# A change to a kernel

A Trainium2 kernel in raw Bass for eight cores. Each change is traced through the code before it is run; then its result is given, and at the end why.

## The inputs

The reference program's inputs, by name, type and shape, before any split over the cores:

~~~text
L0_attn_hidden_states: float32 [1, 2048, 128]
L0_attn_Wq: float32 [128, 128]
L0_attn_bq: float32 [128]
L0_attn_Wk: float32 [128, 128]
L0_attn_bk: float32 [128]
L0_attn_Wv: float32 [128, 128]
L0_attn_bv: float32 [128]
L0_attn_Wo: float32 [128, 128]
L0_attn_bo: float32 [128]
L0_attn_rel_W: float32 [3, 256]
L0_attn_rel_b: float32 [3]
L0_attn_logical_bias: float32 [16, 3]
L0_attn_gate_W: float32 [16, 128]
L0_attn_gate_b: float32 [16]
L0_ffn_Wr1: float32 [128, 64]
L0_ffn_br1: float32 [64]
L0_ffn_ln_scale: float32 [64]
L0_ffn_ln_bias: float32 [64]
L0_ffn_Wr2: float32 [64, 8]
L0_ffn_br2: float32 [8]
L0_ffn_W1: float32 [8, 128, 1024]
L0_ffn_b1: float32 [8, 1024]
L0_ffn_W2: float32 [8, 512, 128]
L0_ffn_b2: float32 [8, 128]
~~~

## The kernel

This version passes the check below. Parts that the changes do not touch are left out, as marked.

~~~python
from contextlib import ExitStack
import concourse.bass as bass
from concourse import mybir
F32 = mybir.dt.float32
F16 = mybir.dt.float16
I32 = mybir.dt.int32
ALU = mybir.AluOpType
ACT = mybir.ActivationFunctionType
AX_X = mybir.AxisListType.X
P = 128
NCORES = 8
S, D = 2048, 128
H, HD = 16, 8
T = S // P
OWN = S // NCORES
QT = OWN // P
NS = 512
FC = S // NS
CT = NS // P
GROUPS, SIDES, GH = 4, 2, 2
SIDE = P // SIDES
PIECE = GH * HD
LOW_QUERIES, SHIFT_ROW, LOW_KEYS = PIECE, 2 * PIECE, 3 * PIECE
SHIFT_UNIT = 32.0
UQ = P // GH
UNITS = OWN // UQ
STEPS = UNITS * T
PAIRS = GROUPS * FC
# ... lines 29 to 34 stand in the diff
JC = CW // P
CAP = 2.0 ** 62
VG, VH = 4, 2
VP = H // VH
VW = VH * HD + 1
E, F = 8, 512
FT = F // P
R1 = 64
# ... lines 43 to 50 left out
LATER = [("wvT", D), ("woT", GH * D), ("bv", VP * HD), ("bo", D), ("diag", IB), ("wr1", R1), ("br1", R1), ("lns", R1), ("lnb", R1),
         ("wr2", E), ("br2", E), ("b2", D), ("before", E * E), ("b1", E * 2 * FT)]
AT, n = {}, 0
for _name, _w in FIRST + LATER:
    AT[_name] = slice(n, n + _w)
# ... lines 56 to 59 left out
def build(nc, x, consts, w1, w2, out):
    a_dram = nc.dram_tensor("a_parts", [2, OWN, 4, H], F16, kind="Internal").ap()
    p_dram = nc.dram_tensor("p_parts", [QT * HALVES, P, 4, CW], F16, kind="Internal").ap()
    ctx = ExitStack()
    with ctx:
        def sb(name, shape, dt, c=ctx):
            return c.enter_context(nc.sbuf_tensor(name, shape, dt))
        def sem(name, c=ctx):
            return c.enter_context(nc.semaphore(name))
# ... lines 69 to 83 left out
        layer(nc, sb, sem, locals())
# ... lines 85 to 103 left out
def variance_and_bits(nc, dve, done, eps, g, t):
    variance_with_eps(nc, done, eps, g, slice(t, t + 1))
# ... lines 106 to 112 left out
def improve_root(nc, dve, done, g, t):
    for i in range(ROOT_TURNS):
        newton_root(nc, dve, done, g, slice(t, t + 1), 3 * i)
# ... lines 116 to 127 left out
def layer(nc, sb, sem, g):
# ... lines 129 to 131 left out
    p_dram, a_dram, w1, w2, out = g["p_dram"], g["a_dram"], g["w1"], g["w2"], g["out"]
    with ExitStack() as ctx:
# ... lines 134 to 142 left out
        qum = sb("qum", [P, GROUPS, OWN], F16, ctx)
        qud = sb("qud", [P, GROUPS, OWN], F16, ctx)
        qb = sb("qb", [P, UNITS, GROUPS, GH, UQ], F16, ctx)
# ... lines 146 to 152 left out
        turn = sb("turn", [P, QT, 4], F32, ctx)
        gates = sb("gates", [P, QT * H + UNITS * HPS], F32, ctx)
        gate = gates[:, 0:QT * H].rearrange("p (t h) -> p t h", t=QT)
# ... lines 156 to 158 left out
        gparts = sb("gparts", [P, 2, QT, 2, 2, H], F16, ctx)
        ast = sb("ast", [P, QT * BLOCKS, H], F16, ctx)
        diag = sb("diag", [P, IB], F16, ctx)
        acur = sb("acur", [P, QT, BLOCKS * H, IB], F16, ctx)
        ex = sb("ex", [P, QT, 2, 2, NS], F32, ctx)
        prob = sb("prob", [P, QT, HALVES, 2, CW], F32, ctx)
# ... lines 165 to 167 left out
        stacks = {(0, 0): pst[:, 0], (0, 1): pst[:, 1], (1, 0): pst2, (1, 1): pst[:, 0]}
# ... lines 169 to 184 left out
        lgt = sb("lgt", [P, QT, E], F32, ctx)
        pairs = sb("pairs", [P, E, E], F32, ctx)
        same = sb("same", [P, E, E], F32, ctx)
        chosen = sb("chosen", [P, QT, E], F32, ctx)
        row = sb("row", [P, QT], F32, ctx)
        apart = sb("apart", [P, QT, E], F32, ctx)
        wts = sb("wts", [P, QT, E], F32, ctx)
        down_wts = sb("down_wts", [P, QT, E], F32, ctx)
        wtT = sb("wtT", [E, QT, P], F32, ctx)
        b1s = sb("b1s", [P, E, 2 * FT], F32, ctx)
        G = sb("G", [P, PACE, P], F32, ctx)
        hid = sb("hid", [P, 2, FT, P], F32, ctx)
        w1p = prob[:, :, :, :, :].rearrange("p t c r k -> p (t c r k)").bitcast(F16).rearrange(
            "p (e a n) -> p e a n", e=E, a=2)
# ... lines 199 to 205 stand in the diff
                 "w1_in0", "w1_in1", "w2_in", "w_sc", "w_hi", "w_lo", "b1_sc", "xn2", "xt2_ps", "xt2", "x_hi", "x_lo", "h_ps",
                 "gelu_exp", "hT_ps", "hT", "l_ps", "sig", "wd", "wT_ps", "wT", "b2_ps", "b2_in", "x2ps", "x1ps", "gl", "hd",
                 "yps", "acc", "out"]
        s = {name: sem("a_" + name, ctx) for name in names}
        for c in range(FC):
            s[f"x{c}"] = sem(f"a_x{c}", ctx)
# ... lines 212 to 218 stand in the diff
            for name in ("ag", "rs", "h", "hrs", "hg", "r", "w"):
# ... lines 220 to 226 stand in the diff
        OWN_QUERIES = (1, 2)
        NATURAL = 3
        BUSY_BANKS = (7, 3)
        ROUTE = (6, 7)
        X2_BANKS, X1_BANKS = (0, 2, 4), (1, 3, 5)
        SUM_BANK = 6
        HIDDEN = QT * E * FT
# ... lines 234 to 236 left out
        def cols(c):
            return slice(c * NS, (c + 1) * NS)
        def unit(n):
            return divmod(n, P // UQ)
        def relation_sums(t, c):
            half, at = divmod(c, FC // HALVES)
            return prob[:, t, half, :, at * NS:(at + 1) * NS]
        def hidden(n):
            rest, ft = divmod(n, FT)
            t, e = divmod(rest, E)
            return t, e, ft, rest
        def half_of(t, c):
            return t * HALVES + c
        def parts_of(t, c):
            return pp[:, half_of(t, c) % 2].rearrange("p (r n) k -> p r n k", n=2)
        with nc.Block() as block:
            @block.sync
            def _(sp):
                xv = x_view(g["x"])
                for c in range(FC):
                    sp.dma_start(xs[:, CT * c:CT * (c + 1), :], xv[:, CT * c:CT * (c + 1), :]).then_inc(s[f"x{c}"], 16)
                sp.dma_start(cst[:, N_FIRST:], g["consts"][:, N_FIRST:]).then_inc(s["later"], 16)
                def stack_keys(half):
                    sp.wait_ge(s["kl"], 2 * (half + 1))
                    here = slice(half * CW, (half + 1) * CW)
                    for first, part in ((0, kh), (LOW_QUERIES, kh), (LOW_KEYS, kl)):
                        for v in range(SIDES):
                            sp.dma_start(kst[v * SIDE + first:v * SIDE + first + PIECE, :, here],
                                         part[v * SIDE:(v + 1) * SIDE, here]).then_inc(s[f"k_in{half}"], 16)
                def stack_probabilities(t, c):
                    k = half_of(t, c)
                    sp.wait_ge(s["hi"], 2 * (k + 1))
                    sp.wait_ge(s["lo"], 2 * (k + 1))
                    if (t, c) == (0, 1):
                        for half in range(HALVES):
                            sp.wait_ge(s[f"k_in{half}"], K_INS)
                    if (t, c) == (1, 0):
                        sp.wait_ge(s["sum0"], FC)
                        sp.wait_ge(s["sum1"], FC)
                    if (t, c) == (1, 1):
                        sp.wait_ge(s["scores"], T + JC)
                    for w in range(P // UQ):
                        mine = slice(w * UQ, (w + 1) * UQ)
# ... lines 280 to 292 stand in the diff
                for z in range(2):
                    sp.dma_start(a_dram[z].rearrange("(t p) a h -> p t (a h)", p=P),
# ... lines 295 to 305 stand in the diff
                    elif e == 1:
                        sp.wait_ge(s["kc"], FC)
                        sp.wait_ge(s["v_ps"], FC)
# ... lines 309 to 324 stand in the diff
                for t in range(QT):
                    sp.wait_ge(s["acc"], E * (t + 1))
                    sp.dma_start(out[t * P:(t + 1) * P, :], xs[:, t, :]).then_inc(s["out"], 16)
                sp.wait_ge(s["out"], 16 * QT)
            @block.gpsimd
            def _(pool):
                nc.gpsimd.memset(ones[:, :], 1.0).then_inc(s["w_small"], 1)
# ... lines 332 to 335 left out
                pool.wait_ge(s["first"], 16)
                nc.gpsimd.tensor_tensor(wnat[:, 0:2], C("relI")[:, 0:2], C("relI")[:, 2:3].to_broadcast([P, 2]),
                                        ALU.subtract).then_inc(s["w_nat"], 1)
                nc.gpsimd.tensor_copy(wnat[:, 2:], C("gateT")).then_inc(s["w_nat"], 1)
                nc.gpsimd.tensor_tensor(drb[:, :], C("relb")[:, 0:2], C("relb")[:, 2:3].to_broadcast([P, 2]),
                                        ALU.subtract).then_inc(s["w_nat"], 1)
# ... lines 342 to 348 left out
                for r in range(3):
                    nc.gpsimd.tensor_scalar(dJb[:, r, :], ones[:, :], dJ[:, r:r + 1], 1.0, ALU.mult,
                                            ALU.mult).then_inc(s["w_rel"], 1)
                nc.gpsimd.tensor_scalar(wqs[:, :, :].rearrange("p g n -> p (g n)"), C("wqS"), QSCALE, 1.0,
                                        ALU.mult, ALU.mult).then_inc(s["w_q"], 1)
                nc.gpsimd.tensor_scalar(bqs[:, :], C("bqS"), QSCALE, 1.0, ALU.mult, ALU.mult).then_inc(s["w_q"], 1)
                nc.gpsimd.tensor_copy(zm[:, :], C("zmask")).then_inc(s["w_q"], 1)
# ... lines 356 to 361 stand in the diff
                    t, w = unit(n)
                    blocks = slice(n * UB, (n + 1) * UB)
                    rows = slice(w * UB * H, (w + 1) * UB * H)
                    nc.gpsimd.tensor_tensor(
                        acur[:, t, rows, :],
                        ast[:, blocks, :].rearrange("p b (h a) -> p (b h) a", a=1).to_broadcast([P, UB * H, IB]),
                        diag[:, :].rearrange("p (a i) -> p a i", a=1).to_broadcast([P, UB * H, IB]),
# ... lines 369 to 376 left out
                def lows(t, c, first=0, classes=2):
                    end = first + classes
                    pool.wait_ge(s["hi"], 2 * half_of(t, c) + end)
                    a = parts_of(t, c)
                    nc.gpsimd.tensor_tensor(a[:, first:end, 1, :], prob[:, t, c, first:end, :], a[:, first:end, 0, :],
                                            ALU.subtract).then_inc(s["lo"], classes)
                def highs(t, c):
                    for w in range(P // UQ):
                        pool.wait_ge(s[f"p_out{w}"], 16 * (c + 1))
                    for r in range(2):
                        pool.wait_ge(s["prob"], 2 * half_of(t, c) + r + 1)
                        nc.gpsimd.tensor_copy(parts_of(t, c)[:, r, 0, :], prob[:, t, c, r, :]).then_inc(s["hi"], 1)
                def queries(n):
                    full = [P, GROUPS, GH, UQ]
                    mine = qud[:, :, n * UQ:(n + 1) * UQ]
                    nc.gpsimd.tensor_tensor(qb[:, n], mine.rearrange("p g (a i) -> p g a i", a=1).to_broadcast(full),
                                            zm[:, :].rearrange("p (a z b) -> p a z b", a=1, b=1).to_broadcast(full),
                                            ALU.mult).then_inc(s["qb"], 1)
                pool.wait_ge(s["qud"], GROUPS)
# ... lines 396 to 399 left out
                for c in range(FC // HALVES, FC):
                    sums(0, c)
                pool.wait_ge(s["a_in"], 16 * 2 * SIDES)
# ... lines 403 to 411 left out
                    queries(n)
                    diagonal(n)
                nc.gpsimd.tensor_tensor(xs[:, 0:QT, :], xs[:, 0:QT, :],
                                        C("bo").rearrange("p (a d) -> p a d", a=1).to_broadcast([P, QT, D]),
                                        ALU.add).then_inc(s["bo"], 1)
                b1 = C("b1").rearrange("p (e n) -> p e n", e=E)
                nc.gpsimd.tensor_copy(b1s[:, :, FT:], b1[:, :, FT:]).then_inc(s["b1_sc"], 1)
# ... lines 419 to 425 stand in the diff
                    pool.wait_ge(s["w_hi"], e + 1)
# ... lines 427 to 442 stand in the diff
            @block.scalar
            def _(act):
                act.dma_start(cst[:, 0:N_FIRST], g["consts"][:, 0:N_FIRST]).then_inc(s["first"], 16)
                act.preload_act_table_set("natural_log_exp_and_others")
                def root(c):
                    rough_root(nc, act, s["rs"], g, slice(CT * c, CT * (c + 1)), ROOT_STEPS * c)
                def tokens(c):
# ... lines 450 to 454 left out
                def high_queries():
                    act.wait_ge(s["w_q"], 4)
                    for gr in range(GROUPS):
                        act.wait_ge(s["q_ps"], gr // 2 * 2 + 2)
                        nc.scalar.activation(qum[:, gr, :], banks[OWN_QUERIES[gr // 2]][:, gr % 2 * OWN:(gr % 2 + 1) * OWN],
                                             ACT.Identity, bias=bqm[:, gr:gr + 1], scale=C("qmask")).then_inc(s["qum"], 1)
                def relation_exps(c, t):
                    act.wait_ge(s["turn"], 3)
                    if c >= 2:
                        act.wait_ge(s[f"sum{t}"], c - 1)
                    for e in range(4):
# ... lines 466 to 468 left out
                        nc.scalar.activation(to, banks[row % 4], ACT.Exp, bias=turn[:, t, e:e + 1],
                                             scale=1.0 if e == 2 else -1.0).then_inc(s["ex"], 1)
                def logarithm(t, c, r):
                    act.wait_ge(s[f"sum{t}"], (c + 1) * FC // HALVES)
                    a = prob[:, t, c, r, :]
                    nc.scalar.activation(a, a, ACT.Ln, bias=1.0).then_inc(s["ln"], 1)
                def probability(t, c, r):
                    act.wait_ge(s["ln"], 2 * half_of(t, c) + r + 1)
                    a = prob[:, t, c, r, :]
                    nc.scalar.activation(a, a, ACT.Exp, scale=-1.0).then_inc(s["prob"], 1)
# ... lines 479 to 482 left out
                def highs(c, r):
                    act.wait_ge(s["prob"], 2 * half_of(0, c) + r + 1)
                    nc.scalar.copy(parts_of(0, c)[:, r, 0, :], prob[:, 0, c, r, :]).then_inc(s["hi"], 1)
# ... lines 486 to 499 left out
                act.wait_ge(s["nat"], 3)
                nc.scalar.activation(gates[:, :], gates[:, :], ACT.Exp, scale=-1.0).then_inc(s["gexp"], 1)
# ... lines 502 to 509 left out
                for r in range(2):
                    highs(0, r)
# ... lines 512 to 520 left out
                highs(1, 0)
                def shift_rows(n):
                    act.wait_ge(s["sh_ps"], n + 1)
                    act.wait_ge(s["qb"], n + 1)
                    row = SIDE + SHIFT_ROW
                    nc.scalar.copy(qb[row:row + GH, n].rearrange("p g z i -> p (g z i)"),
# ... lines 527 to 537 left out
                def copy_transposed(n):
# ... lines 539 to 542 left out
                    nc.scalar.copy(attT[:, :, w * UQ:(w + 1) * UQ],
# ... lines 544 to 562 left out
                    nc.scalar.activation(apart[:, t, :], apart[:, t, :], f, scale=scale).then_inc(s["sig"], 1)
                def gelu(n):
                    t, e, ft, _ = hidden(n)
                    act.wait_ge(s["x2ps"], n + 1)
                    if n == 0:
                        act.wait_ge(s["b1_sc"], 2)
                    if n >= PACE:
                        act.wait_ge(s["hd"], n - PACE + 1)
# ... lines 571 to 576 stand in the diff
                               ROUTE_AT["copy_hidden"]: (copy_hidden, 0), ROUTE_AT["sigmoid"]: (sigmoid, 0)})
                for k in range(STEPS):
                    n, j = divmod(k, T)
                    exps(k)
                    if n > 0 and j == 0:
                        copy_outputs(n - 1)
                    if n > 0 and j == OUT_TRANSPOSE_AT - 1:
# ... lines 584 to 598 left out
            @block.vector
            def _(dve):
                def statistics(c):
# ... lines 602 to 611 left out
                    return slice(CT * c, CT * (c + 1))
# ... lines 613 to 617 left out
                def root(c):
                    newton_root(nc, dve, s["rs"], g, slice(CT * c, CT * (c + 1)), ROOT_STEPS * c)
# ... lines 620 to 634 left out
                dve.wait_ge(s["nat_ps"], 1)
                dve.wait_ge(s["w_nat"], 3)
                nat = banks[NATURAL][:, 0:QT * (2 + H)].rearrange("p (t n) -> p t n", t=QT)
                nc.vector.tensor_tensor(alpha[:, :, :], nat[:, :, 0:2],
                                        drb[:, :].rearrange("p (a n) -> p a n", a=1).to_broadcast([P, QT, 2]),
                                        ALU.add).then_inc(s["nat"], 1)
                nc.vector.tensor_tensor(gate, nat[:, :, 2:],
                                        C("gateb").rearrange("p (a n) -> p a n", a=1).to_broadcast([P, QT, H]),
                                        ALU.add).then_inc(s["nat"], 1)
                nat2 = banks[NATURAL][:, P:P + UNITS * HPS].rearrange("p (n h) -> p n h", n=UNITS)
                nc.vector.tensor_tensor(gate2, nat2,
                                        C("gateb2").rearrange("p (a n) -> p a n", a=1).to_broadcast([P, UNITS, HPS]),
                                        ALU.add).then_inc(s["nat"], 1)
                dve.wait_ge(s["nat"], 1)
                nc.vector.tensor_scalar(turn[:, :, 0:2], alpha[:, :, :], -1.0, None, ALU.mult).then_inc(s["turn"], 1)
                nc.vector.tensor_tensor(turn[:, :, 2], alpha[:, :, 1], alpha[:, :, 0], ALU.subtract).then_inc(s["turn"], 1)
                nc.vector.tensor_tensor(turn[:, :, 3], alpha[:, :, 0], alpha[:, :, 1], ALU.subtract).then_inc(s["turn"], 1)
                for gr in range(GROUPS):
                    dve.wait_ge(s["qum"], gr // 2 * 2 + 2)
                    nc.vector.scalar_tensor_tensor(qud[:, gr, :], banks[OWN_QUERIES[gr // 2]][:, gr % 2 * OWN:(gr % 2 + 1) * OWN],
                                                   bqs[:, gr:gr + 1], qum[:, gr, :], ALU.add,
                                                   ALU.subtract).then_inc(s["qud"], 1)
                low_keys(1)
                dve.wait_ge(s["gexp"], 1)
                nc.vector.tensor_scalar(gates[:, :], gates[:, :], 1.0, None, ALU.add).then_inc(s["gate"], 1)
                dve.wait_ge(s["gate"], 1)
                nc.vector.reciprocal(gates[:, :], gates[:, :]).then_inc(s["gate"], 1)
                dve.wait_ge(s["w_small"], 4)
                nc.vector.scalar_tensor_tensor(dL[:, 2, :], dL[:, 0, :], 0.0, dL[:, 1, :], ALU.max, ALU.max).then_inc(s["gate"], 1)
                dve.wait_ge(s["gate"], 3)
                for r in range(2):
                    nc.vector.tensor_tensor(gated[:, :, r, :], gate, dL[:, r:r + 1, 0:H].to_broadcast([P, QT, H]),
                                            ALU.mult).then_inc(s["gate"], 1)
                nc.vector.scalar_tensor_tensor(gtop[:, :, :], gate2, 1.0 / SHIFT_UNIT,
                                               dL[:, 2:3, H:].to_broadcast([P, UNITS, HPS]), ALU.mult, ALU.mult).then_inc(s["gate"], 1)
                dve.wait_ge(s["gate"], 6)
                for t in range(QT):
                    twice = gated[:, t, :, :].rearrange("p r (a h) -> p r a h", a=1).to_broadcast([P, 2, 2, H])
                    nc.vector.tensor_copy(gparts[:, 0, t], twice).then_inc(s["gparts"], 1)
                for t in range(QT):
                    twice = gated[:, t, :, :].rearrange("p r (a h) -> p r a h", a=1).to_broadcast([P, 2, 2, H])
                    dve.wait_ge(s["gparts"], t + 1)
                    nc.vector.tensor_tensor(gparts[:, 1, t], twice, gparts[:, 0, t], ALU.subtract).then_inc(s["gparts"], 1)
                def sums(c):
                    dve.wait_ge(s["ex"], EXPS * c + 4)
                    a = relation_sums(0, c)
                    nc.vector.tensor_tensor(a, a, ex[:, 0, c % 2, :, :], ALU.add).then_inc(s["add0"], 1)
                    dve.wait_ge(s["add0"], c + 1)
                    nc.vector.tensor_scalar(a, a, CAP, None, ALU.min).then_inc(s["sum0"], 1)
                def cap_last():
# ... lines 685 to 694 stand in the diff
                        nc.vector.reduce_max(mx[:, m:m + 1], psM[:, m % 2, :], AX_X).then_inc(s["mxused"], 1)
                def two_maxima(n, p):
                    if p == 0:
                        dve.wait_ge(s["mrow"], n)
                    for i, v in enumerate((1, 0)):
                        m = SIDES * p + v
                        dve.wait_ge(s["mxs"], MAXS * n + SIDES * p + i + 1)
                        nc.vector.reduce_max(mx[:, m:m + 1], psM[:, v, :], AX_X).then_inc(s["mxused"], 1)
                def shift(n):
# ... lines 704 to 709 left out
                    for z in range(GH):
                        half = slice(z * UQ, (z + 1) * UQ)
                        nc.vector.scalar_tensor_tensor(
                            shpad[half, :, :].rearrange("p g (v r) -> p g v r", v=SIDES)[:, :, :, SHIFT_ROW + z],
                            mrow[half, :].rearrange("p (g v) -> p g v", v=SIDES), -1.0 / SHIFT_UNIT,
                            gtop[half, n, :].rearrange("p (g v) -> p g v", v=SIDES), ALU.mult,
                            ALU.subtract).then_inc(s["sh"], 1)
                def shift_rows(n):
                    dve.wait_ge(s["sh_ps"], n + 1)
                    dve.wait_ge(s["qb"], n + 1)
                    nc.vector.tensor_copy(qb[SHIFT_ROW:SHIFT_ROW + GH, n].rearrange("p g z i -> p (g z i)"),
                                          psX[SHIFT_ROW:SHIFT_ROW + GH, :]).then_inc(s["shrow"], 1)
                def normalize(n):
# ... lines 723 to 728 left out
                    for z in range(GH):
                        half = slice(z * UQ, (z + 1) * UQ)
                        nc.vector.tensor_tensor(att[half, :, :].rearrange("p (a r) d -> p a r d", a=VP // VG),
                                                v[half, :, :, z * HD:(z + 1) * HD],
                                                den[half, :, :].rearrange("p a (r b) -> p a r b", b=1)
                                                .to_broadcast([UQ, VP // VG, VG, HD]), ALU.mult).then_inc(s["att"], 1)
# ... lines 735 to 795 left out
                def rank(t):
# ... lines 797 to 800 left out
                    nc.vector.tensor_tensor(l, banks[ROUTE[t]][:, 3 * P:3 * P + E], C("br2"), ALU.add).then_inc(done, 1)
                    dve.wait_ge(done, 1)
                    mine = l.rearrange("p (e a) -> p e a", a=1).to_broadcast([P, E, E])
                    other = l.rearrange("p (a e) -> p a e", a=1).to_broadcast([P, E, E])
                    nc.vector.tensor_tensor(pairs[:, :, :], other, mine, ALU.is_gt).then_inc(done, 1)
                    nc.vector.tensor_tensor(same[:, :, :], other, mine, ALU.is_equal).then_inc(done, 1)
# ... lines 807 to 810 left out
                    nc.vector.tensor_tensor(flat(same), flat(same), C("before"), ALU.mult).then_inc(done, 1)
# ... lines 812 to 821 left out
                def compare(t):
# ... lines 823 to 826 left out
                    nc.vector.scalar_tensor_tensor(apart[:, t, :], l, 2.0, row[:, t:t + 1].to_broadcast([P, E]), ALU.mult,
# ... lines 828 to 841 left out
                def copy_weights(t):
                    dve.wait_ge(s["wT_ps"], t + 1)
                    nc.vector.tensor_copy(wtT[:, t, :], banks[ROUTE[t]][0:E, 0:P]).then_inc(s["wT"], 1)
# ... lines 845 to 858 left out
                def gather(to):
                    t, e = divmod(to, E)
# ... lines 861 to 870 left out
                low_keys(2)
                low_keys(3)
                maxima(0, 2)
                sums(1)
                maxima(2, CAP_AT)
                cap_last()
                maxima(CAP_AT, MAXS)
# ... lines 878 to 884 stand in the diff
                    if n + 1 < UNITS and j == SHIFT_AT:
                        shift(n + 1)
                    for of, p in PAIRS_AT[k]:
                        two_maxima(of, p)
                    if n + 1 < UNITS and j == SHIFT_AT:
                        shift_rows(n + 1)
                    if n > 0 and j == OUTPUTS_AT:
# ... lines 892 to 919 left out
                last = QT - 1
# ... lines 921 to 927 left out
                for n in range(HIDDEN):
# ... lines 929 to 932 left out
                    if n in beside:
                        beside[n](last)
                    if ft == FT - 2 and to > 0:
                        gather(to - 1)
                gather(QT * E - 1)
            @block.tensor
            def _(pe):
                pe.wait_ge(s["first"], 16)
# ... lines 941 to 950 left out
                def natural():
                    pe.wait_ge(s["w_nat"], 3)
# ... lines 953 to 955 left out
                    for n in range(UNITS):
                        for z in range(GH):
                            ins = nc.tensor.matmul(banks[NATURAL][z * UQ:(z + 1) * UQ, P + n * HPS:P + (n + 1) * HPS],
                                                   xT[:, n * UQ:(n + 1) * UQ],
                                                   wnat[:, 2 + H + z * HPS:2 + H + (z + 1) * HPS], start=True, stop=True)
                    ins.then_inc(s["nat_ps"], 1)
                def own_queries():
                    pe.wait_ge(s["w_q"], 4)
                    for gr in range(GROUPS):
                        nc.tensor.matmul(banks[OWN_QUERIES[gr // 2]][:, gr % 2 * OWN:(gr % 2 + 1) * OWN], wqs[:, gr, :],
                                         xT[:, 0:OWN], start=True, stop=True).then_inc(s["q_ps"], 1)
                def logits(c, r):
                    row = 3 * c + r
                    if row in OWN_QUERIES:
                        pe.wait_ge(s["qud"], 2 * OWN_QUERIES.index(row) + 2)
                    if row == NATURAL:
                        pe.wait_ge(s["nat"], 3)
# ... lines 973 to 985 left out
                def max_product(n, m, out):
                    c, gr, v = max_of(m)
                    side = slice(v * SIDE, (v + 1) * SIDE)
                    nc.tensor.matmul(out, qb[side, n, gr].rearrange("p z i -> p (z i)"), kst[side, gr, cols(c)],
                                     start=True, stop=True).then_inc(s["mxs"], 1)
                def maxima(lo, hi):
                    for m in range(lo, hi):
                        if m == 0:
                            pe.wait_ge(s["qb"], 1)
# ... lines 995 to 997 left out
                def one_maximum(n, p, v):
                    if p == 0:
                        pe.wait_ge(s["qb"], n + 1)
                    pe.wait_ge(s["mxused"], MAXS * n + (SIDES * p - v if p > 0 else 0))
                    max_product(n, SIDES * p + v, psM[:, v, :])
# ... lines 1003 to 1013 left out
                    for gr in range(GROUPS):
                        ins = nc.tensor.transpose(psX[:, gr * P:(gr + 1) * P], shpad[:, gr, :], C("ident"))
                    ins.then_inc(s["sh_ps"], 1)
                def score_bank(k, v):
                    return psS[:, k % 2, v * NS:(v + 1) * NS]
                def bias(k, block, v, own):
                    n, j = divmod(k, T)
# ... lines 1021 to 1027 stand in the diff
                                            start=own and block == 0, stop=not own and block == UB - 1,
                                            skip_group_check=True)
                def bias_waits(k):
                    n, j = divmod(k, T)
                    t, w = unit(n)
                    c, jj = divmod(j, JC)
# ... lines 1034 to 1040 stand in the diff
                        pe.wait_ge(s["exps"], k - 1)
                def own_biases(k):
                    bias_waits(k)
                    for block in range(UB):
                        for v in range(SIDES):
                            bias(k, block, v, True)
                def other_biases(k):
                    pe.wait_ge(s["own"], SIDES * (k + 1))
                    for block in range(UB):
                        for v in range(SIDES):
                            ins = bias(k, block, v, False)
                    ins.then_inc(s["scores"], 1)
                def product(k, gr, v):
                    n, j = divmod(k, T)
                    side = slice(v * SIDE, (v + 1) * SIDE)
                    ins = nc.tensor.matmul(score_bank(k, v)[:, gr * P:(gr + 1) * P], kst[side, gr, j * P:(j + 1) * P],
                                           qb[side, n, gr].rearrange("p z i -> p (z i)"), start=False, stop=False,
# ... lines 1058 to 1060 left out
                def shift_ready(k):
                    n, j = divmod(k, T)
                    if j == 0:
                        pe.wait_ge(s["shrow"], SIDES * (n + 1))
                def products(k):
                    shift_ready(k)
                    for gr in range(GROUPS):
                        for v in range(SIDES):
                            product(k, gr, v)
                def scores_beside_maxima(k, n, p):
                    other_biases(k - 1)
                    one_maximum(n, p, 1)
                    bias_waits(k)
                    for block in range(UB):
                        bias(k, block, 0, True)
# ... lines 1076 to 1078 left out
                    for block in range(UB):
                        bias(k, block, 1, True)
                        if block % 2 == 0:
                            product(k, 2 + block // 2, 0)
# ... lines 1083 to 1085 left out
                def times_v(k):
# ... lines 1087 to 1090 left out
                    for a in range(VP // VG):
                        for r in range(VG):
                            at = a * VG + r
                            ins = nc.tensor.matmul(psO[32 * r:32 * r + VW, a * P:(a + 1) * P], V[:, j, at, :],
                                                   ET[:, k % 2, at * P:(at + 1) * P], start=j == 0 and a == 0,
# ... lines 1096 to 1125 left out
                def router_logits(t):
                    pe.wait_ge(s["hT"], t + 1)
                    nc.tensor.matmul(banks[ROUTE[t]][:, 3 * P:3 * P + E], hT[:, t, :], C("wr2")[0:R1, :],
                                     start=True, stop=True).then_inc(s["l_ps"], 1)
                def transpose_weights(t):
                    pe.wait_ge(s[f"w{t}"], 1)
                    nc.tensor.transpose(banks[ROUTE[t]][0:E, 0:P], wts[:, t, :], C("ident")).then_inc(s["wT_ps"], 1)
                def weighted_b2(t):
                    pe.wait_ge(s["wT"], t + 1)
                    nc.tensor.matmul(banks[ROUTE[t]][:, 2 * P:3 * P], wtT[:, t, :], C("b2")[0:E, :],
                                     start=True, stop=True).then_inc(s["b2_ps"], 1)
                def up(n):
# ... lines 1138 to 1146 left out
                    for half, done, used, bank in ((1, "x2ps", "gl", X2_BANKS[n % PACE]), (0, "x1ps", "hd", X1_BANKS[n % PACE])):
                        if n >= PACE:
                            pe.wait_ge(s[used], n - PACE + 1)
                        here = slice(half * F + ft * P, half * F + (ft + 1) * P)
                        for k, (wpart, xpart) in enumerate(((0, 0), (0, 1), (1, 0))):
                            ins = nc.tensor.matmul(banks[bank][:, 0:P], w1p[:, e, wpart, here], xp[:, xpart, t, :],
                                                   start=k == 0, stop=k == 2)
                        ins.then_inc(s[done], 1)
                def down(to, ft):
                    t, e = divmod(to, E)
# ... lines 1157 to 1173 left out
                pe.wait_ge(s["w_rel"], 3)
# ... lines 1175 to 1217 left out
                    own_biases(k)
                beside = {ROUTE_AT["transpose_tokens"]: transpose_tokens, ROUTE_AT["router_hidden"]: router_hidden,
                          ROUTE_AT["transpose_hidden"]: transpose_hidden, ROUTE_AT["router_logits"]: router_logits}
                for k in range(STEPS):
                    n, j = divmod(k, T)
                    pairs = PAIRS_AT[k]
                    if k > 1 and pairs:
# ... lines 1225 to 1235 stand in the diff
                        pe.wait_ge(s["zero_o"], 1)
                    if k > 1:
                        times_v(k - 2)
                    if n > 0 and j == OUTPUTS_AT:
                        outputs(n - 1)
                    if n > 0 and j == OUT_TRANSPOSE_AT:
                        out_transpose(n - 1)
# ... lines 1243 to 1248 left out
                other_biases(STEPS - 1)
# ... lines 1250 to 1260 left out
                for n in range(2, HIDDEN):
                    t, e, ft, to = hidden(n)
                    up(n)
                    if to > 0:
                        for part in DOWN_AT[ft]:
                            down(to - 1, part)
                    if n in beside:
                        beside[n](UNITS - 1 if n == LAST_AT["out_transpose"] else QT - 1)
                for part in range(FT):
                    down(QT * E - 1, part)
def x_view(x):
    return x.rearrange("(t p) d -> p t d", p=P)
def max_of(m):
    c, rest = divmod(m, SIDES * GROUPS)
    return c, rest // SIDES, rest % SIDES
# ... lines 1276 to 1297 left out
def kernel(**inputs):
    import numpy as np
    import concourse.bacc as bacc
    from concourse.bass_utils import run_bass_kernel_spmd
    g = {n: np.asarray(inputs["L0_" + n]) for n in _NAMES}
    packed = np.zeros((P, N_CONST), np.float32)
    def put(name, a):
        packed[:, AT[name]] = a
    put("wvT", g["attn_Wv"].T)
    def by_tile(a):
        return a.reshape(SIDES, GROUPS, GH, HD, -1)
    put("wkC", by_tile(g["attn_Wk"]).transpose(0, 2, 3, 1, 4).reshape(D, D).T)
    put("bkC", by_tile(g["attn_bk"]).transpose(0, 2, 3, 1, 4).reshape(D, 1))
    wo = g["attn_Wo"].T.reshape(VP, GH, HD, D).transpose(0, 2, 1, 3)
    packed[:VP * HD, AT["woT"]] = wo.reshape(VP * HD, GH * D)
    def by_side(a):
        return a.reshape(SIDES, GROUPS, GH, -1).transpose(2, 1, 0, 3)
    gate_w = by_side(g["attn_gate_W"]).reshape(H, D)
    put("gateT", np.concatenate([g["attn_gate_W"], gate_w]).T)
    put("relI", g["attn_rel_W"][:, :D].T)
    put("relJ", g["attn_rel_W"][:, D:].T)
    wq = by_tile(g["attn_Wq"]).reshape(SIDES, GROUPS, PIECE, D).transpose(1, 0, 2, 3)
    bq = by_tile(g["attn_bq"]).reshape(SIDES, GROUPS, PIECE, 1).transpose(1, 0, 2, 3)
    wq_rows = np.zeros((GROUPS, SIDES, 4, PIECE, D), np.float32)
    bq_rows = np.zeros((GROUPS, SIDES, 4, PIECE, 1), np.float32)
# ... lines 1323 to 1325 left out
    put("wqS", wq_rows.reshape(GROUPS * P, D).T)
    put("bqS", bq_rows.reshape(GROUPS, P).T)
    low = np.zeros((SIDES, 4, PIECE), np.float32)
    low[:, 1] = 1
    put("qmask", low.reshape(P, 1))
    put("zmask", np.tile(np.repeat(np.eye(GH, dtype=np.float32), HD, axis=0), (P // PIECE, 1)))
    put("gateb2", np.repeat(by_side(g["attn_gate_b"]).reshape(GH, HPS), UQ, axis=0))
    bias = g["attn_logical_bias"]
    sides = np.repeat(by_side(bias).reshape(GH, HPS, 3).transpose(0, 2, 1), UQ, axis=0)
    put("bias", np.concatenate([np.broadcast_to(bias.T, (P, 3, H)), sides], 2).reshape(P, -1))
    bv = g["attn_bv"].reshape(VP, GH, HD).transpose(1, 0, 2)
    put("bv", np.repeat(bv.reshape(GH, VP * HD), UQ, axis=0))
    for name, src in (("bo", "attn_bo"), ("relb", "attn_rel_b"), ("gateb", "attn_gate_b"),
# ... lines 1339 to 1345 stand in the diff
    put("before", np.tri(E, E, -1, dtype=np.float32).reshape(1, -1))
    put("b1", g["ffn_b1"].reshape(E, 2 * FT, P).transpose(2, 0, 1).reshape(P, -1))
    shared = {"consts": packed, "w1": np.ascontiguousarray(inputs["L0_ffn_W1"]),
              "w2": np.ascontiguousarray(inputs["L0_ffn_W2"])}
    x = np.asarray(inputs["L0_attn_hidden_states"])[0]
    in_maps = [{"x": np.ascontiguousarray(np.concatenate([x[c * OWN:], x[:c * OWN]])), **shared} for c in range(NCORES)]
    nc = bacc.Bacc("TRN2", target_bir_lowering=False, num_devices=1)
# ... lines 1353 to 1356 left out
    return np.concatenate([r.results[c]["out"] for c in range(NCORES)]).reshape(1, S, D)
~~~

## The check

Each version is built for the chip and then run in the instruction-level simulator with its race detector on. The run must end, and the outputs must be finite and agree with the reference within bounds. A version can fail by a data race, a semaphore race, a deadlock, NaN or inf, wrong values, a read of memory that it has not written, or a refusal by the build. The simulator fills memory that was never written with NaN and refuses most reads of bytes that still belong to an earlier tile.

## Change 1, to the kernel above

~~~diff
--- before.py
+++ after.py
@@ -29,6 +29,7 @@
 MAXS = SIDES * PAIRS
 HPS = H // SIDES
 IB = 8
+WHOLE_ROWS, ROWS = 4 * IB, 6 * IB
 BLOCKS = P // IB // SIDES
 HALVES = 2
 CW = S // HALVES
@@ -199,7 +200,7 @@
         w2s = pst[:, 1].rearrange("p b k -> p (b k)").bitcast(F32).rearrange("p (e n d) -> p e n d", e=E, n=FT)
         w1raw = [xs[:, T - 2 * F // D:, :].rearrange("p t d -> p (t d)"), xT[:, S - 2 * F:]]
         names = ["first", "later", "bn", "rs", "xn", "tr", "xt", "kc", "kh", "kl", "units", "w_small", "w_q",
-                 "w_nat", "w_rel", "q_ps", "qum", "qud", "qb", "nat_ps", "nat", "turn", "gexp", "gate", "gparts", "a_out", "a_in",
+                 "w_nat", "w_rel", "q_ps", "qum", "qud", "qb", "nat_ps", "nat", "turn", "gexp", "gate", "gparts", "zero_a", "a_out", "a_in",
                  "v_ps", "v", "v_ones", "b_ps", "ex", "add0", "add1", "add_last", "sum0", "sum1", "ln", "prob", "hi", "lo",
                  "acur", "mxs", "mxused", "mrow", "zero_sh", "sh", "sh_ps", "shrow", "zero_o", "own", "scores",
                  "exps", "av", "osb", "o_ps", "den", "att", "attb", "aT_ps", "aT", "y_ps", "bo", "y", "st",
@@ -212,7 +213,8 @@
         for half in range(HALVES):
             s[f"k_in{half}"] = sem(f"a_k_in{half}", ctx)
             for w in range(P // UQ):
-                s[f"st_in{half}{w}"] = sem(f"a_st_in{half}{w}", ctx)
+                for v in range(SIDES):
+                    s[f"st_in{half}{w}{v}"] = sem(f"a_st_in{half}{w}{v}", ctx)
         for w in range(P // UQ):
             s[f"p_out{w}"] = sem(f"a_p_out{w}", ctx)
         for t in range(QT):
@@ -220,7 +222,7 @@
                 s[f"{name}{t}"] = sem(f"e_{name}{t}", ctx)
         K_INS = 16 * 3 * SIDES
         UB = UQ // IB // SIDES
-        ST_INS = 16 * 2 * SIDES
+        ST_INS = 16 * 2
         QSCALE = float(HD) ** -0.5
         TRANSPOSED = VALUES = (7, 4)
         KEYS = (5, 6, 7, 4)
@@ -280,13 +282,20 @@
                         sp.dma_start(p_dram[k, mine], pp[mine, k % 2]).then_inc(s[f"p_out{w}"], 16)
                     for w in range(P // UQ):
                         mine = slice(w * UQ, (w + 1) * UQ)
-                        by_row = p_dram[k, mine].rearrange("(b v i) a n -> v (i a) b n", v=SIDES, i=IB)
+                        whole = p_dram[k, mine].rearrange("(b v i) a n -> v (i a) b n", v=SIDES, i=IB)
+                        high = p_dram[k, mine, 0:4:2].rearrange("(b v i) r n -> v (i r) b n", v=SIDES, i=IB)
                         sp.wait_ge(s[f"p_out{w}"], 16 * (k + 1))
                         for v in range(SIDES):
-                            for z in range(2):
-                                first = v * SIDE + z * (SIDE // 2)
-                                sp.dma_start(stacks[t, c][first:first + SIDE // 2, w * UB:(w + 1) * UB, :],
-                                             by_row[v]).then_inc(s[f"st_in{c}{w}"], 16)
+                            if w > 0:
+                                sp.wait_ge(s[f"st_in{c}{w - 1}{v}"], ST_INS * (t + 1))
+                            sp.dma_start(stacks[t, c][v * SIDE:v * SIDE + WHOLE_ROWS, w * UB:(w + 1) * UB, :],
+                                         whole[v]).then_inc(s[f"st_in{c}{w}{v}"], 16)
+                        for v in range(SIDES):
+                            sp.wait_ge(s[f"st_in{c}{w}{v}"], ST_INS * t + 16)
+                            sp.dma_start(stacks[t, c][v * SIDE + WHOLE_ROWS:v * SIDE + ROWS, w * UB:(w + 1) * UB, :],
+                                         high[v]).then_inc(s[f"st_in{c}{w}{v}"], 16)
+                    for v in range(SIDES):
+                        sp.wait_ge(s[f"st_in{c}{P // UQ - 1}{v}"], ST_INS * (t + 1))
                 sp.wait_ge(s["units"], 1)
                 stack_keys(0)
                 sp.wait_ge(s["gparts"], 2 * QT)
@@ -295,11 +304,12 @@
                                  gparts[:, z].rearrange("p t r n h -> p t (r n h)")).then_inc(s["a_out"], 16)
                 stack_keys(1)
                 sp.wait_ge(s["a_out"], 16 * 2)
+                sp.wait_ge(s["zero_a"], 1)
                 for z in range(2):
-                    from_queries = a_dram[z].rearrange("(b v i) a h -> v (i a) b h", v=SIDES, i=IB)
+                    first, last = ((0, WHOLE_ROWS), (WHOLE_ROWS, ROWS))[z]
+                    from_queries = a_dram[z][:, 0:4:1 + z].rearrange("(b v i) a h -> v (i a) b h", v=SIDES, i=IB)
                     for v in range(SIDES):
-                        first = v * SIDE + z * (SIDE // 2)
-                        sp.dma_start(ast[first:first + SIDE // 2, :, :], from_queries[v]).then_inc(s["a_in"], 16)
+                        sp.dma_start(ast[v * SIDE + first:v * SIDE + last, :, :], from_queries[v]).then_inc(s["a_in"], 16)
                 def load_w1(e):
                     if e == 0:
                         sp.wait_ge(s["xn"], T)
@@ -309,16 +319,18 @@
                         sp.wait_ge(s["b_ps"], 3 * FC)
                     else:
                         sp.wait_ge(s["w_lo"], e - 1)
-                    sp.dma_start(w1raw[e % 2], w1[e, :, :]).then_inc(s[f"w1_in{e % 2}"], 16)
+                    for half in range(2):
+                        if half:
+                            sp.wait_ge(s[f"w1_in{e % 2}"], 16 * (2 * (e // 2) + 1))
+                        here = slice(half * F, (half + 1) * F)
+                        sp.dma_start(w1raw[e % 2][:, here], w1[e, :, here]).then_inc(s[f"w1_in{e % 2}"], 16)
                 for c in range(HALVES):
                     stack_probabilities(0, c)
                 load_w1(0)
                 load_w1(1)
-                stack_probabilities(1, 0)
-                load_w1(2)
-                load_w1(3)
-                stack_probabilities(1, 1)
-                for e in range(E // QT, E):
+                for c in range(HALVES):
+                    stack_probabilities(1, c)
+                for e in range(2, E):
                     load_w1(e)
                 sp.wait_ge(s["scores"], 2 * T)
                 sp.dma_start(w2s, w2.rearrange("e (n p) d -> p e n d", p=P)).then_inc(s["w2_in"], 16)
@@ -356,6 +368,7 @@
                 pool.wait_ge(s["w_q"], 3)
                 nc.gpsimd.tensor_scalar(bqm[:, :], bqs[:, :], C("qmask"), 1.0, ALU.mult, ALU.mult).then_inc(s["w_q"], 1)
                 nc.gpsimd.memset(V[:, :, :, VW - 1:VW], 1.0).then_inc(s["v_ones"], 1)
+                nc.gpsimd.memset(ast[:, :, :], 0.0).then_inc(s["zero_a"], 1)
                 pool.wait_ge(s["later"], 16)
                 nc.gpsimd.tensor_copy(diag[:, :], C("diag")).then_inc(s["acur"], 1)
                 def diagonal(n):
@@ -419,7 +432,7 @@
                 nc.gpsimd.tensor_scalar(b1s[:, :, 0:FT], b1[:, :, 0:FT], WSCALE, 1.0, ALU.mult, ALU.mult).then_inc(s["b1_sc"], 1)
                 def split_w1(e):
                     raw = w1raw[e % 2]
-                    pool.wait_ge(s[f"w1_in{e % 2}"], 16 * (e // 2 + 1))
+                    pool.wait_ge(s[f"w1_in{e % 2}"], 32 * (e // 2 + 1))
                     nc.gpsimd.tensor_scalar(raw, raw, WSCALE, 1.0, ALU.mult, ALU.mult).then_inc(s["w_sc"], 1)
                     pool.wait_ge(s["w_sc"], e + 1)
                     nc.gpsimd.tensor_copy(w1p[:, e, 0, :], raw).then_inc(s["w_hi"], 1)
@@ -427,16 +440,14 @@
                     nc.gpsimd.tensor_tensor(w1p[:, e, 1, :], raw, w1p[:, e, 0, :], ALU.subtract).then_inc(s["w_lo"], 1)
                 pool.wait_ge(s["hi"], 2 * HALVES)
                 pool.wait_ge(s["lo"], 2 * HALVES)
-                split_w1(0)
                 highs(1, 0)
                 lows(1, 0)
-                split_w1(1)
-                split_w1(2)
+                for e in range(2):
+                    split_w1(e)
                 highs(1, 1)
                 lows(1, 1)
-                split_w1(3)
                 pool.wait_ge(s["lo"], 2 * QT * HALVES)
-                for e in range(E // QT, E):
+                for e in range(2, E):
                     split_w1(e)
                 for roots in ("rs1", "hrs1"):
                     improve_root_beside(nc, pool, s[roots], g, QT - 1)
@@ -571,6 +582,7 @@
                     nc.scalar.activation(G[:, n % PACE, :], banks[X2_BANKS[n % PACE]][:, 0:P], ACT.Gelu_apprx_tanh,
                                          bias=b1s[:, e, FT + ft:FT + ft + 1], scale=1.0 / WSCALE).then_inc(s["gl"], 1)
                 shift_rows(0)
+                highs(1, 1)
                 pieces = [(step, 1, c, r) for c in range(HALVES) for step in (logarithm, probability) for r in range(2)]
                 beside = dict(zip((2, 4, 6, 8, 10, 12, 14, 17), pieces))
                 beside.update({ROUTE_AT["copy_tokens"]: (copy_tokens, 0), ROUTE_AT["router_gelu"]: (router_gelu, 0),
@@ -685,10 +697,6 @@
                     dve.wait_ge(s["add_last"], FC // HALVES)
                     a = prob[:, 0, HALVES - 1, :, :]
                     nc.vector.tensor_scalar(a, a, CAP, None, ALU.min).then_inc(s["sum0"], FC // HALVES)
-                def highs(t, c, r):
-                    dve.wait_ge(s["prob"], 2 * half_of(t, c) + r + 1)
-                    dve.wait_ge(s["hi"], 2 * half_of(t, c) + r)
-                    nc.vector.tensor_copy(parts_of(t, c)[:, r, 0, :], prob[:, t, c, r, :]).then_inc(s["hi"], 1)
                 def maxima(lo, hi):
                     for m in range(lo, min(hi, MAXS)):
                         dve.wait_ge(s["mxs"], m + 1)
@@ -878,7 +886,6 @@
                 dve.wait_ge(s["v"], FC)
                 nc.vector.memset(psO[:, :], 0.0).then_inc(s["zero_o"], 1)
                 shift(0)
-                highs(0, 1, 1)
                 shift_rows(0)
                 for k in range(STEPS):
                     n, j = divmod(k, T)
@@ -1021,7 +1028,7 @@
                     t, w = unit(n)
                     c, jj = divmod(j, JC)
                     rows = v if own else 1 - v
-                    side, b, at = slice(rows * SIDE, (rows + 1) * SIDE), w * UB + block, (SIDES * block + rows) * IB
+                    side, b, at = slice(rows * SIDE, rows * SIDE + ROWS), w * UB + block, (SIDES * block + rows) * IB
                     return nc.tensor.matmul(score_bank(k, v).rearrange("p (h i) -> p h i", h=HPS)[:, :, at:at + IB],
                                             stacks[t, c][side, b, jj * P:(jj + 1) * P],
                                             acur[side, t, b * H + HPS * v:b * H + HPS * (v + 1), :],
@@ -1034,7 +1041,8 @@
                     if j == 0:
                         pe.wait_ge(s["acur"], n + 2)
                     if jj == 0:
-                        pe.wait_ge(s[f"st_in{c}{w}"], ST_INS * (t + 1))
+                        for v in range(SIDES):
+                            pe.wait_ge(s[f"st_in{c}{w}{v}"], ST_INS * (t + 1))
                     if k == 0:
                         pe.wait_ge(s["ex"], EXPS * FC)
                     if k >= 2:
@@ -1225,11 +1233,12 @@
                         scores_beside_maxima(k, *pairs[0])
                         pairs = pairs[1:]
                     else:
-                        if k > 0:
+                        if k > 1:
                             other_biases(k - 1)
-                        if k > 1:
                             own_biases(k)
                         products(k)
+                        if k == 0:
+                            other_biases(0)
                     for of, p in pairs:
                         two_maxima(of, p)
                     if k == 2:
@@ -1339,7 +1348,11 @@
                       ("br1", "ffn_br1"), ("lns", "ffn_ln_scale"), ("lnb", "ffn_ln_bias"), ("br2", "ffn_br2")):
         put(name, g[src][None, :])
     put("ident", np.eye(P, dtype=np.float32))
-    put("diag", np.tile(np.repeat(np.eye(IB, dtype=np.float32), 4, axis=0), (2 * SIDES, 1)))
+    eye = np.eye(IB, dtype=np.float32)
+    side_rows = np.zeros((SIDE, IB), np.float32)
+    side_rows[0:WHOLE_ROWS] = np.repeat(eye, 4, axis=0)
+    side_rows[WHOLE_ROWS:ROWS] = np.repeat(eye, 2, axis=0)
+    put("diag", np.tile(side_rows, (SIDES, 1)))
     put("wr1", g["ffn_Wr1"])
     packed[:R1, AT["wr2"]] = g["ffn_Wr2"]
     packed[:E, AT["b2"]] = g["ffn_b2"]
~~~

### Trace

1. Hunks in order.
- Constants `WHOLE_ROWS, ROWS` = 32, 48.
- Names: new semaphore `zero_a`.
- `st_in` is split by `v`, and `ST_INS` becomes 32.
- SP `stack_probabilities`: DMAs of 32 and 16 rows into `stacks`, with new waits.
- SP `ast` loads: a wait on `zero_a`, new row ranges, and a stepped slice of `a_dram`.
- SP `load_w1`: two halves of 512 columns, and the order against `stack_probabilities`.
- Pool: memset of `ast`, `split_w1` count and order.
- ACT: `highs(1, 1)` added. DVE: `highs` removed.
- PE: `bias` contracts over 48 rows, `bias_waits` waits on two semaphores, and `other_biases(0)` moves to k=0.
- Host: new `diag`.

2. Do the rows still pair the right factors? In `gparts`, the four-wide index is (r n), with `twice` repeating over n; z=0 is the high part and z=1 the low part. `parts_of` puts the high part at n=0 and the low part at n=1. Rows 0..31 of a side hold p[r,n] for i=0..7 at partition 4i+a, against `a_dram[0][:, 0:4:1]` at 4i+a. Rows 32..47 hold `p_dram[k, mine, 0:4:2]`, which is a=0 and a=2: the high parts of r=0 and r=1. They meet `a_dram[1][:, 0:4:2]`, the low gates of r=0 and r=1. Lost is only low times low, about 2^-22 of a term. `side_rows` repeats eye four times over 0..31 and twice over 32..47, matching 4i+a and 2i+r.

3. Do the access patterns merge and fit? For `high`, r has stride 2·CW and i has 4·CW; two r steps equal one i step, so (i r) is one dimension of 16. For `a_dram`, r has 2·H and i has 4·H, the same. Destinations: `stacks[...][v*64+32 : v*64+48, 4 blocks, :]` is [16, 4, 1024] and `high[v]` is 16, b=64/16=4, 1024. `ast` is [32 or 16, 16, 16], and 256/(2·8)=16 blocks. Sizes agree.

4. Who writes rows 48..63? `bias` reads `rows*64 : rows*64+48` of both `stacks` and `acur`, that is 0..47 or 64..111, so the unwritten stack rows are never read. `diagonal` reads all 128 partitions of `ast`, and `memset(ast[:, :, :], 0.0)` covers 48..63 and 112..127. Is the memset ordered with the DMAs? SP has `wait_ge(s["zero_a"], 1)` before both. Is it ordered with Pool's own read? Pool instruction order alone is not enough, but Pool waits `a_in` at 64, and all four increments come after SP saw `zero_a`. Closed. The memset stands before `pool.wait_ge(s["later"], 16)` and waits for nothing SP issues afterwards.

5. Is K=48 legal? The operands start at partitions 0 and 64, which are row-tile starts, and both have 48 rows. The array's sub-tiles are 32 rows, and 48 rows fit in the 64 from either start. Output partitions are still 128 and the moving side has 8·8=64 columns. The two sides occupy different row halves, as before. The Trainium skill's PSUM page says different row tiles must not write one bank at once; `other_biases` still waits `own >= 2(k+1)` before crossing sides.

6. `st_in` counts. Per (c, w, v): t=0 gives 16 (whole), then SP waits 32·0+16, and the high DMA brings 32. t=1: SP waits 48, then 64. PE waits 32(t+1) for both v, so 32 and 64. Can one DMA's partial increments satisfy another's wait? Each semaphore has one DMA in flight, because the high one waits for the whole one. The t=1 increments follow the wait at the function's end (w=1) or the wait inside w=1 (w=0), so the value is already 32 by then. PE's t=0 waits cannot be met ambiguously.

7. Overwrite of `pst[:, 0]` by (1,1): SP waits `scores >= 16+8=24`. Steps 16..23 are the last with t=0, c=0; k=24 reads `pst[:, 1]`. Each `scores` increment follows the last `other_biases` of its step, so 24 covers k=23. `w2s` over `pst[:, 1]` waits 32, the end of t=0.

8. Does moving `other_biases` keep each once? k=0: products(0), other(0). k=1, else branch: products(1) only. k=2: other(1), own(2) (or `scores_beside_maxima`, which calls `other_biases(k - 1)` itself). k=63: other(62), and `other_biases(STEPS - 1)` after. Each once. other(0) needs `own >= 2`; the incrementing lines of `product` are left out, but products(0) is the only product at k=0 and precedes the wait. own(2) into banks of k=0 waits `exps >= 1`, reachable since score 1 is now raised earlier. products(1) uses `psS[:, 1]`, other banks than other(0).

9. The fourth `hi`. ACT's `highs(1, 1)` is c=1, r=1, t=0: it waits `prob >= 4` and writes `parts_of(0,1)[:, 1, 0]`, the bytes the removed DVE copy wrote. ACT's four copies finish in queue order, so the removed `hi >= 3` wait is not needed. Could `shift_rows(0)` in front of it cycle? It needs `qb >= 1` and `sh_ps >= 1`. PE maxima needed `qb >= 1` before DVE could reach its old copy, so `qb` never depended on the fourth `hi`. `sh_ps` needs `shift(0)`, ahead of the old DVE copy too, plus PE's transposes. Lines 1175 to 1217 are left out, so what PE waits for in front of those is not printed. `own_biases(0)` waits `acur >= 2`, and Pool's order around lines 403 to 411 is hidden; the last printed call before the main loop is `own_biases(k)`, and nothing after it issues the first transposes. They therefore precede that last call, though not provably every hidden one. No cycle is shown.

10. The rest of the waits. SP (0,1) needs `hi` 4 and `k_in`; both key stacks were issued earlier. Pool then: `hi`/`lo` 4, highs(1,0), which waits `p_out >= 16` and `prob` 5 and 6 (ACT pieces from k=2 on, needing only t=0 stacks), lows(1,0), then split 0 and 1. SP load_w1(0) and (1) come before (1,0) and wait on early work. highs(1,1) waits `p_out >= 32` and `prob` 8 by k=17, and PE reaches k=31 with t=0 stacks alone. SP (1,0) needs `hi` 6, given by Pool before split(0). SP (1,1) needs `hi` 8 and scores 24, neither needing w1 loads 2 and up. No cycle.

11. `w1_in`: load e waits 16(2(e//2)+1) between halves: e=0: 16, e=2: 48, e=6: 112. Pool waits 32, 64, 96, 128. One DMA per semaphore is in flight. Load 2 waits `w_lo >= 1`, when split 0 no longer reads `raw`. Each half is 512 of 1024 columns, both written.

12. `w1p` over `prob`: e takes 2048 fp16, which is 1024 fp32, one (t,c,r) slice. e=0,1 lie on (0,0,·), freed by `hi` 4 and `lo` 4. Splits from e=2 on wait `lo >= 8`, after which no slice of `prob` is live: `ln` and `prob` are finished and both parts taken.

13. Semaphores grow by five. The named list and the loops come to well under 256, the number on the core, of which some are reserved, though the list is not wholly needed here. No SBUF tensor grows.

14. Weighing: no printed line shows a fault. The riskiest new access is the read of `ast` rows 48..63 and the DMAs over the memset bytes, closed by `sp.wait_ge(s["zero_a"], 1)` and Pool's `a_in` wait. Residual risk sits in the hidden order around ACT's `shift_rows(0)` before the fourth `hi`, and in the 48-row operands. The forecast is a pass.

Verdict before the run: it passes the check (chance of passing: 85 in 100).

### Result

The version passed the check. It also gave the right result on a Trainium2 chip.

## Why change 1 passed

A near version failed with a semaphore race:

~~~text
SemaphoreRace: SP (I-89) waits for semaphore $201 a_st_in00 >= 16, which can be met by SP (I-86) (incremented it to 16) and also by SP (I-87) (incremented it to 32): on hardware the wait may pass after either.
~~~

From that version to this one (the hunks that bear on the fault; one other is left out):

~~~diff
--- before.py
+++ after.py
@@ -214,5 +214,6 @@
             s[f"k_in{half}"] = sem(f"a_k_in{half}", ctx)
             for w in range(P // UQ):
-                s[f"st_in{half}{w}"] = sem(f"a_st_in{half}{w}", ctx)
+                for v in range(SIDES):
+                    s[f"st_in{half}{w}{v}"] = sem(f"a_st_in{half}{w}{v}", ctx)
         for w in range(P // UQ):
             s[f"p_out{w}"] = sem(f"a_p_out{w}", ctx)
@@ -222,6 +223,5 @@
         K_INS = 16 * 3 * SIDES
         UB = UQ // IB // SIDES
-        ST_INS = 16 * 2 * SIDES
-        AHEAD = 2
+        ST_INS = 16 * 2
         QSCALE = float(HD) ** -0.5
         TRANSPOSED = VALUES = (7, 4)
@@ -286,13 +286,15 @@
                         high = p_dram[k, mine, 0:4:2].rearrange("(b v i) r n -> v (i r) b n", v=SIDES, i=IB)
                         sp.wait_ge(s[f"p_out{w}"], 16 * (k + 1))
-                        asked = ST_INS // 16 * t
-                        for first, last, part in ((0, WHOLE_ROWS, whole), (WHOLE_ROWS, ROWS, high)):
-                            for v in range(SIDES):
-                                if asked >= ST_INS // 16 * t + AHEAD:
-                                    sp.wait_ge(s[f"st_in{c}{w}"], 16 * (asked - AHEAD + 1))
-                                sp.dma_start(stacks[t, c][v * SIDE + first:v * SIDE + last, w * UB:(w + 1) * UB, :],
-                                             part[v]).then_inc(s[f"st_in{c}{w}"], 16)
-                                asked += 1
-                    sp.wait_ge(s[f"st_in{c}{P // UQ - 1}"], ST_INS * (t + 1))
+                        for v in range(SIDES):
+                            if w > 0:
+                                sp.wait_ge(s[f"st_in{c}{w - 1}{v}"], ST_INS * (t + 1))
+                            sp.dma_start(stacks[t, c][v * SIDE:v * SIDE + WHOLE_ROWS, w * UB:(w + 1) * UB, :],
+                                         whole[v]).then_inc(s[f"st_in{c}{w}{v}"], 16)
+                        for v in range(SIDES):
+                            sp.wait_ge(s[f"st_in{c}{w}{v}"], ST_INS * t + 16)
+                            sp.dma_start(stacks[t, c][v * SIDE + WHOLE_ROWS:v * SIDE + ROWS, w * UB:(w + 1) * UB, :],
+                                         high[v]).then_inc(s[f"st_in{c}{w}{v}"], 16)
+                    for v in range(SIDES):
+                        sp.wait_ge(s[f"st_in{c}{P // UQ - 1}{v}"], ST_INS * (t + 1))
                 sp.wait_ge(s["units"], 1)
                 stack_keys(0)
~~~

The place most easily broken is the pacing of the stack DMAs. The near version put both sides of one `w` on `a_st_in00` and kept two DMAs in flight (`AHEAD = 2`). Its third DMA waited for `16 * (asked - AHEAD + 1)` = 16. The message shows I-86 raising the count to 16 and I-87 to 32, so either could meet I-89's wait.

The rule comes from the message. The Trainium skill's DMA page gives the ground: two DMAs in flight on one semaphore mix their per-engine increments, so a value below their full sum does not say which has landed.

Here `s[f"st_in{c}{w}{v}"]` gives each side its own count. `sp.wait_ge(s[f"st_in{c}{w}{v}"], ST_INS * t + 16)` lets the 16-row DMA start only after the 32-row one. At t=0 the counts are 16, then 32; at t=1 they are 48, then 64. The waits for `ST_INS * (t + 1)`, for `w - 1` and at the function's end, settle each semaphore before t=1.

In the near version that wait only paced issue: the DMAs write disjoint rows, and the PE wait needed all 64. Harm on a chip is therefore unlikely; not run.

The trace in hindsight. The forecast was right. Step 6 decided it: one DMA in flight per semaphore, with values 16, 32, 48 and 64, which recount correctly. Steps 7, 8, 10, 11 and 12 also recount correctly: 24 and 32 scores, `hi` 6 and 8, `w1_in` waits of 16, 48 and 112, and 1024 fp32 per expert. Step 8 rested on left-out lines for the `own` increments. Step 9 rested on them for PE's order before the loop; the pass settles that no cycle exists. Step 13 gave no count for "well under 256"; the printed list has 96 names and the loops add 30, 126 in all, so it holds. The chip result settles that the 48-row operands give right values.

To carry over. When a change paces several DMAs by waiting on a shared semaphore, list which DMAs are in flight at each intermediate wait. If the wait does not count the increment of one of them, and that increment is ordered neither after the wait nor after the increments that the wait counts, give each stream its own semaphore, and check that it is settled before reuse.
